# A change to a kernel

A Trainium2 kernel in raw Bass for eight cores. Each change is traced through the code before it is run; then its result is given, and at the end why.

## The inputs

From the reference program:

~~~python
kernel_name = 'mk_conv_preact_d2_conv_nchw256_b1e158'
_drawn_inputs = setup_inputs
def setup_inputs(seed: int = 0):
    np.random.seed(seed)
    _w = jnp.asarray
    def _rec_inputs():
        import jax
        import jax.numpy as jnp
        _gk = jax.random.key(seed)
        x = -0.000125 + 0.9999 * jax.random.normal(jax.random.fold_in(_gk, 1), (8, 256, 128, 128), jnp.float32)
        return x
    x = _rec_inputs()
    def _L0_conv_setup():
        import jax, jax.numpy as jnp
        import numpy as np
        HEADS = 4
        DIM_HEAD = 32
        EPS = 1e-05
        key = jax.random.key(seed)
        ks = jax.random.split(key, 4)
        B, dim, H, W = (8, 256, 128, 128)
        hidden = HEADS * DIM_HEAD
        x = jax.random.normal(ks[0], (B, dim, H, W), dtype=jnp.float32)
        qkv_w = jax.random.normal(ks[1], (3 * hidden, dim), dtype=jnp.float32) * (1.0 / np.sqrt(dim))
        conv_w = jax.random.normal(ks[2], (dim, hidden), dtype=jnp.float32) * (1.0 / np.sqrt(hidden))
        conv_b = jax.random.normal(ks[3], (dim,), dtype=jnp.float32) * 0.01
        gamma = jnp.ones((dim,), dtype=jnp.float32)
        beta = jnp.zeros((dim,), dtype=jnp.float32)
        return {'x': x, 'qkv_w': qkv_w, 'conv_w': conv_w, 'conv_b': conv_b, 'gamma': gamma, 'beta': beta}
    _L0_conv_all = _L0_conv_setup()
    _L0_conv_in = {k: v for k, v in _L0_conv_all.items() if k in ('qkv_w', 'conv_w', 'conv_b', 'gamma', 'beta', )}
    del _L0_conv_all
    def _L1_conv_setup():
        import jax, jax.numpy as jnp
        import numpy as np
        key = jax.random.key(seed)
        k1, k2, k3, k4 = jax.random.split(key, 4)
        B, C, O, H, W = (32, 256, 256, 56, 56)
        HID = max(C // 16, 8)
        x = jax.random.normal(k1, (B, C, H, W), dtype=jnp.float32)
        w_conv = jax.random.normal(k2, (O, C, 1, 1), dtype=jnp.float32) / np.sqrt(C)
        w_se1 = jax.random.normal(k3, (HID, C), dtype=jnp.float32) / np.sqrt(C)
        w_se_out = jax.random.normal(k4, (O * C, HID), dtype=jnp.float32) / np.sqrt(HID)
        return {'x': x, 'w_conv': w_conv, 'w_se1': w_se1, 'w_se_out': w_se_out}
    _L1_conv_all = _L1_conv_setup()
    _L1_conv_in = {k: v for k, v in _L1_conv_all.items() if k in ('w_conv', 'w_se1', 'w_se_out', )}
    del _L1_conv_all
    return {
        "x": x,
        "L0_conv_qkv_w": _L0_conv_in["qkv_w"],
        "L0_conv_conv_w": _L0_conv_in["conv_w"],
        "L0_conv_conv_b": _L0_conv_in["conv_b"],
        "L0_conv_gamma": _L0_conv_in["gamma"],
        "L0_conv_beta": _L0_conv_in["beta"],
        "L1_conv_w_conv": _L1_conv_in["w_conv"],
        "L1_conv_w_se1": _L1_conv_in["w_se1"],
        "L1_conv_w_se_out": _L1_conv_in["w_se_out"],
    }
def setup_inputs(seed=0):
    import zlib
    import numpy as np
    out = dict(_drawn_inputs(seed))
    spreads = {'L0_conv_gamma': (1.0, 0.6), 'L0_conv_beta': (0.0, 0.1)}
    factors = {'L0_conv_qkv_w': 8.0, 'L0_conv_conv_w': 8.0, 'L0_conv_conv_b': 8.0}
    for name, (base, spread) in spreads.items():
        noise = np.random.default_rng([zlib.crc32(name.encode()), seed]).standard_normal(out[name].shape)
        drawn = base * np.exp(spread * noise) if base else spread * noise
        out[name] = jnp.asarray(drawn.astype(out[name].dtype))
    for name, factor in factors.items():
        out[name] = (out[name] * factor).astype(out[name].dtype)
    return out
~~~

## The kernel

This version passes the check below. Parts that the changes do not touch are left out, as marked.

~~~python
import concourse.bass as bass
from concourse import mybir
from contextlib import ExitStack
F32 = mybir.dt.float32
F32R = mybir.dt.float32r
BF16 = mybir.dt.bfloat16
ALU = mybir.AluOpType
ACT = mybir.ActivationFunctionType
AXX = mybir.AxisListType.X
P = 128
HEADS, DH = 4, 32
HID = HEADS * DH
GC = 8
# ... lines 14 to 19 stand in the diff
    NCH = x.shape[0]
    NH = x.shape[2]
    N = NCH * T
    C = NH * P
    J = se1_t.shape[2]
    S1C = C + 2
    JS = P // J
# ... lines 27 to 31 left out
    with ctx:
        def sb(name, shape, dtype=F32):
            return ctx.enter_context(nc.sbuf_tensor(name, shape, dtype))
        def sem(name):
            return ctx.enter_context(nc.semaphore(name))
        x_sb = sb("x_sb", [P, NCH, NH, T])
        ident = sb("ident", [P, P])
        ones = sb("ones", [P, 2 * NT])
        spots = sb("spots", [P, P])
        group = sb("group", [P, P])
        headmask = sb("headmask", [P, P])
        wide = sb("wide", [P, NH * 3 * HID + NH * P])
        wT = wide[:, 0:NH * 3 * HID].rearrange("p (h o) -> p h o", h=NH)
        sT = wide[:, NH * 3 * HID:].rearrange("p (h c) -> p h c", h=NH)
        WB = wT[:, :, 0:C]
        wqk = sb("wqk", [P, 2, NH, 2 * HID], F32R)
        MThl = wqk[:, :, :, :].rearrange("p s h o -> p (s h o)")[:, 0:2 * C].rearrange("p (s c) -> p s c", s=2)
        convT = sb("convT", [P, C])
        w1T = sb("w1T", [P, NH, C])
        se1T = sb("se1T", [P, NH, J])
        vecs = sb("vecs", [P, 3, NH])
# ... lines 53 to 58 stand in the diff
        qc = work[:, 6 * T:8 * T].rearrange("p (u n) -> p u n", u=2)
        e_hl = sb("e_hl", [P, NT, 2, P], F32R)
        WS = e_hl[:, :, :, :].rearrange("p t s c -> p (t s c)").rearrange("p (s h o) -> p s h o", s=2, h=NH)
        xhl = sb("xhl", [P, 2, 2, NH, T], F32R)
        qhl = sb("qhl", [P, 2, 2 * T], F32R)
        qhl_tok = qhl[:, :, :].rearrange("p u (t s c) -> p u t s c", t=NT, s=2)
# ... lines 65 to 74 stand in the diff
        alpha = sb("alpha", [P, 2])
        acc = sb("acc", [P, S1C])
        k_sum = sb("k_sum", [P, 1])
# ... lines 78 to 84 stand in the diff
        gram_q = sb("gram_q", [P, HID])
        mu = sb("mu", [P, 2])
        bn = sb("bn", [P, NH, NCH, 6])
        mv = sb("mv", [P, 2, NH, 2])
        meanx = sb("meanx", [P, NH])
        MOST = NCH - 10
        SIDE = [MOST + 2 * n for n in range(3)]
        side_mean, side_sq, side_dev, side_dd, side_d = (ctxm[:, n * len(SIDE):(n + 1) * len(SIDE)] for n in range(5))
        side_shift = ctxm[:, 32:34]
        MORE = MOST / (NCH - MOST)
        sm = sb("sm", [P, 22, NH])
        (DEV, SVAR, RR, NB, DELTA, D2, VB, RS, A, TT, CC, SQS, AD, MEAN1, VAR1, DEV1, S1, R1,
         VEC, DD, NM, MR) = (sm[:, n, :] for n in range(22))
# ... lines 98 to 103 stand in the diff
        DV, NADSQ, ADSQ, DEVSQ, MEANX = NM, SVAR, D2, DEV, VAR1
        hid = convT[:, 0:4]
        sq_all = convT[:, 4:4 + NH * PAIRS].rearrange("p (n h) -> p h n", h=NH)
        sq_cols = [convT[:, 4 + NH * n:4 + NH * (n + 1)] for n in range(PAIRS)]
        sq_half = convT[:, 4 + NH * PAIRS:5 + NH * PAIRS]
# ... lines 109 to 115 stand in the diff
        raw_slots = [work[:, 2 * w * T:2 * (w + 1) * T].rearrange("p (c n) -> p c n", c=2) for w in (3, 0, 1)]
        raw_slots = [xt[:, 0, :].rearrange("p (c n) -> p c n", c=2), raw_slots[0],
                     xt[:, 1, :].rearrange("p (c n) -> p c n", c=2)] + raw_slots[1:]
        raw_slot = [n % 5 for n in range(PAIRS)]
        raw_use = [raw_slot[:n + 1].count(raw_slot[n]) for n in range(PAIRS)]
# ... lines 121 to 127 stand in the diff
        x1_first = xt_flat[:, 0:4 * T].rearrange("p (s h n) -> p s h n", s=2, h=NH)
        PS = ctx.enter_context(nc.psum_tensor("PS", [P, 8, T], F32))
        ps_k = [PS[:, 0, :], PS[:, 7, :]]
        ps_qc, ps_qt, ps_eT, ps_qT = PS[:, 1, :], PS[:, 2, :], PS[:, 3, :], PS[:, 4, :]
        ps_S, ps_gram = PS[:, 5, 0:S1C], PS[:, 6, 0:2 * HID]
        mix_ring = [PS[:, 2 * n:2 * n + 2, :] for n in range(4)]
        ring = [PS[:, n, :] for n in (4, 5, 6, 7)]
        ps_sT, ps_ctx = [PS[:, 3, 0:P], PS[:, 2, 0:P]], PS[:, 3, C:C + P]
        ps_mt, ps_gm = PS[:, 5, 0:C], PS[:, 3, 0:C]
        ps_wb = [PS[:, 2, 0:C], PS[:, 3, 0:C]]
        ps_gmean1, ps_dev1, ps_hid, ps_const = PS[:, 0, 0:NH], PS[:, 0, 8:8 + NH], PS[:, 0, 16:17], PS[:, 0, 24:24 + NH]
        ps_gvar1 = PS[:, 1, 0:NH]
        def final(n, o, cols):
# ... lines 141 to 148 stand in the diff
        se_bounced, se_in = sem("se_bounced"), [sem(f"se_in{h}") for h in range(NH)]
        pool_step, consts = sem("pool_step"), sem("consts")
# ... lines 151 to 158 stand in the diff
        k_ps, negmax_ready, ek_ready, alpha_ready = (sem(n) for n in ("k_ps", "negmax_ready", "ek_ready", "alpha_ready"))
        eT_ps, eh_ready, el_ready, S_ps, acc_done = (sem(n) for n in ("eT_ps", "eh_ready", "el_ready", "S_ps", "acc_done"))
        xth_ready, xtl_ready = sem("xth_ready"), sem("xtl_ready")
        qc_ps, qc_sb, qt_ps, q_shift = (sem(n) for n in ("qc_ps", "qc_sb", "qt_ps", "q_shift"))
        q_exp, q_inv, qn_ready, qh_ready, ql_ready = (sem(n) for n in ("q_exp", "q_inv", "qn_ready", "qh_ready", "ql_ready"))
        qT_ps, qT_sb, gram_ps = sem("qT_ps"), sem("qT_sb"), sem("gram_ps")
        q_st = [sem(f"q_st{u}") for u in range(2)]
        sT_ps, sT_act, sT_dve, ctx_ps, ctxm_ready, mt_ps = (
            sem(n) for n in ("sT_ps", "sT_act", "sT_dve", "ctx_ps", "ctxm_ready", "mt_ps"))
        mth_ready, mtl_ready, mt_ready = (sem(n) for n in ("mth_ready", "mtl_ready", "mt_ready"))
        gram_ready, mu_ready, gm_ps, ymean_ps, pz_ready, yvar_ps, yvar_ready, a_ready = (
# ... lines 170 to 175 left out
        se1r_ready, hidden_ps, hidden_exp, weights_ready = (sem(n) for n in ("se1r_ready", "hidden_ps", "hidden_exp", "weights_ready"))
        wb_ps, wb_ready, wsh_ready, ws_ready, const_ps = (
            sem(n) for n in ("wb_ps", "wb_ready", "wsh_ready", "ws_ready", "const_ps"))
        x1f_ready, x1h_ready, x1l_pool, x1l_dve, x1_used = (sem(n) for n in ("x1f_ready", "x1h_ready", "x1l_pool", "x1l_dve", "x1_used"))
        stored = sem("stored")
# ... lines 181 to 183 left out
        LAST = ((0, slice(0, T)), (1, slice(0, T // 2)), (1, slice(T // 2, T)))
        block = ctx.enter_context(nc.Block())
        def mix_high_ready(engine, n):
            engine.wait_ge(q_in[raw_slot[n]], 16 * raw_use[n])
# ... lines 188 to 198 stand in the diff
                sp.dma_start(x_sb[:, c:c + size, :, :].rearrange("p c h n -> p c (h n)"),
                             x[c:c + size].rearrange("c p h n -> p c (h n)")).then_inc(x_in[n], 16)
                if n == 1:
                    sp.dma_start(wT[:, :, :], qkv_t).then_inc(wqk_in, 16)
            for h in range(NH):
                sp.dma_start(x_sb[:, NCH - 1, h, :], x[NCH - 1, :, h, :]).then_inc(x_last[h], 16)
# ... lines 205 to 212 left out
            def load_queries(n):
                if n >= 5:
                    sp.wait_ge(mixl_ready, n - 4)
                sp.dma_start(q_raw[n], q_dram[2 * n:2 * n + 2].rearrange("c p n -> p c n"))\
                  .then_inc(q_in[raw_slot[n]], 16)
            def load_se(h, k):
                js = slice(k * (J // SE_PIECES), (k + 1) * (J // SE_PIECES))
                dst = se_0 if h == 0 else xt[:, :, :].rearrange("p u c -> p (u c)").rearrange("p (j o) -> p j o", j=J // 2)
# ... lines 221 to 230 left out
            sp.dma_start(se_dram, se_w[1][:, 0:J // 2, :]).then_inc(se_bounced, 16)
# ... lines 232 to 236 left out
            for u in range(2):
                sp.wait_ge(q_st[u], 16 * (NCH // 2 - 2))
            sp.wait_ge(xtl_ready, NCH - 1)
# ... lines 240 to 251 stand in the diff
            for u in range(2):
                sp.wait_ge(q_st[u], 16 * (NCH // 2))
            sp.wait_ge(se_bounced, 16)
            sp.wait_ge(qc_ps, NCH)
            for n in range(5, PAIRS):
                load_queries(n)
                if n == 8:
                    sp.dma_start(se_1[0], se_dram).then_inc(se_in[1], 16)
# ... lines 260 to 272 left out
        def _(pool):
# ... lines 274 to 302 left out
            step(gp.tensor_tensor(side_dev, side_mean, bn[:, 1, 0, 1:2].to_broadcast([P, len(SIDE)]), ALU.subtract))
            step(gp.tensor_tensor(side_dd, side_dev, side_dev, ALU.mult))
            step(gp.tensor_scalar(side_d, side_dd, T / 2.0, None, ALU.mult))
            step(gp.tensor_tensor(halves[:, :, :, 2], side_sq[:, :, None].to_broadcast([P, len(SIDE), 4]),
                                  side_d[:, :, None].to_broadcast([P, len(SIDE), 4]), ALU.subtract))
            step(gp.tensor_copy(halves[:, :, :, 1], side_mean[:, :, None].to_broadcast([P, len(SIDE), 4])))
# ... lines 309 to 319 stand in the diff
                q4 = q_sb[:, u, :, :].rearrange("p (t e) d -> p t e d", e=HEADS)
                gp.tensor_tensor(q4, q4, qinv[:, u, :].rearrange("p (t e) -> p t e", e=HEADS)[:, :, :, None]
                                 .to_broadcast([P, NT, HEADS, DH]), ALU.mult).then_inc(qn_ready, 1)
            def low_q(g):
                pool.wait_ge(qh_ready, g + 1)
                gp.tensor_tensor(qhl_tok[:, g % 2, :, 1, :], q_tok[:, g % 2, :, :], qhl_tok[:, g % 2, :, 0, :].bitcast(F32),
                                 ALU.subtract).then_inc(ql_ready, 1)
            low_tokens(0)
            for g in range(NCH - 2):
# ... lines 329 to 339 stand in the diff
            def mix_low(n):
                if n < 3:
                    pool.wait_ge(mixh_act, n + 1)
                elif n % 2 == 0:
# ... lines 344 to 346 left out
                gp.tensor_tensor(q_pairs[n][:, :, 1, :], q_raw[n],
                                 q_pairs[n][:, :, 0, :].bitcast(F32), ALU.subtract).then_inc(mixl_ready, 1)
# ... lines 349 to 362 left out
            step(gp.tensor_tensor(CC, TT, A, ALU.mult))
            step(gp.tensor_tensor(CC, CC, vecs[:, 2, :], ALU.add))
            gp.tensor_tensor(MEAN1, CC, MEANX, ALU.add).then_inc(mean1_ready, 1)
            pool.wait_ge(se1_in, 16)
            gp.tensor_copy(se1R[:, :, :].rearrange("p h (j i) -> p (h j) i", i=JS),
                           se1T[:, :, :].rearrange("p h j -> p (h j)")[:, :, None].to_broadcast([P, NH * J, JS])).then_inc(se1r_ready, 1)
            pool.wait_ge(ring_full, NH * (PAIRS - 2))
# ... lines 370 to 379 stand in the diff
                low(1, h)
            for n in range(2, NCH):
                low(n, 0)
        @block.scalar
        def _(act):
# ... lines 385 to 391 stand in the diff
                    act.wait_ge(qc_ps, g - 1)
                sc.activation(xhl[:, g % 2, 0, :, :], x_sb[:, g, :, :], ACT.Copy).then_inc(xh_ready, 1)
            act.wait_ge(x_in[0], 16)
            for g in range(2):
                high(g)
            act.wait_ge(shift_ready, 1)
            for n, c in enumerate(SIDE):
# ... lines 399 to 405 left out
                sc.activation(side_out[:, 2 * n + 1, :, :], x_sb[:, c:c + 2, 1, :], ACT.Square, scale=-0.5,
                              bias=side_shift[:, 0:1], accum_out=side_sq[:, n:n + 1]).then_inc(side_sums, 1)
# ... lines 408 to 412 left out
            for w in (1, 0):
                cols = slice(w * HID, (w + 1) * HID)
                for h in range(NH):
                    sc.activation(wqk[:, 0, h, cols], wT[:, h, cols], ACT.Copy, scale=RR[:, h:h + 1]).then_inc(wh_ready, 1)
            def exp_k(g):
                u = g % 2
                act.wait_ge(negmax_ready, g + 1)
                if g >= 2:
                    act.wait_ge(eT_ps, g - 1)
                sc.activation(e_k[:, u, :], ps_k[u], ACT.Exp, bias=shifts[:, (g + 1) % 3, 0:1],
                              accum_out=k_sum[:, :] if g == NCH - 1 else None).then_inc(ek_ready, 1)
            def rescale(g):
                u = g % 2
                if g >= 2:
                    act.wait_ge(acc_done, g - 1)
                sc.activation(alpha[:, u:u + 1], shifts[:, g % 3, 0:1], ACT.Exp, scale=-1.0,
# ... lines 429 to 446 stand in the diff
                    act.wait_ge(qt_ps, g - 1)
                sc.activation(qc[:, g % 2, :], ps_qc, ACT.Identity, bias=qbias[:, 0:1]).then_inc(qc_sb, 1)
            def exp_q(g):
                act.wait_ge(q_shift, g + 1)
                sc.activation(q_sb[:, g % 2, :, :], q_sb[:, g % 2, :, :], ACT.Exp).then_inc(q_exp, 1)
            def high_q(g):
                act.wait_ge(qn_ready, g + 1)
                if g >= 2:
                    act.wait_ge(gram_ps, g - 1)
                sc.activation(qhl_tok[:, g % 2, :, 0, :], q_tok[:, g % 2, :, :], ACT.Copy).then_inc(qh_ready, 1)
            def copy_qT(g):
                act.wait_ge(qT_ps, g + 1)
                if g >= 2:
                    act.wait_ge(q_st[g % 2], 16 * (g // 2))
                sc.activation(qT[:, g % 2, :], ps_qT, ACT.Copy, accum_out=qs[:, g:g + 1]).then_inc(qT_sb, 1)
# ... lines 462 to 464 left out
            for g in range(NCH - 1):
                if g >= 1:
                    copy_eT(g - 1)
                if g >= 2:
                    high_q(g - 2)
                    exp_q(g - 1)
                    copy_qT(g - 2)
                exp_k(g)
                if g == 0:
# ... lines 474 to 507 stand in the diff
            sc.activation(RS, VB, ACT.Ln).then_inc(ylog_ready, 1)
            act.wait_ge(ylog_ready, 1)
            sc.activation(RS, RS, ACT.Exp, scale=-0.5).then_inc(ypow_ready, 1)
            def squares(n, h):
# ... lines 512 to 514 left out
                sc.activation(scratch[h], x_sb[:, 2 * n:2 * n + 2, h, :], ACT.Square,
                              scale=float(N) ** -0.5, bias=NB[:, h:h + 1], accum_out=sq_cols[n][:, h:h + 1]).then_inc(sq_done, 1)
# ... lines 517 to 524 left out
            for c, col in enumerate((sq_cols[PAIRS - 1][:, 1:2], sq_half)):
                act.wait_ge(ring_used, NH * PAIRS + c)
                sc.activation(scratch[1][:, c, :], x_sb[:, NCH - 2 + c, 1, :], ACT.Square,
                              scale=float(N) ** -0.5, bias=NB[:, 1:2], accum_out=col).then_inc(sq_done, 1)
# ... lines 529 to 531 left out
            sc.activation(R1, S1, ACT.Exp, scale=-0.5).then_inc(r1_ready, 1)
            act.wait_ge(r1_ready, 1)
            def high_mixed(n):
                for h in range(NH):
                    if n == 1:
                        act.wait_ge(ring_full, MIXED)
                    elif n == 2:
                        act.wait_ge(wb_ps, NH)
                    elif h == 0:
# ... lines 541 to 550 stand in the diff
            for n in range(2, NCH):
                high_mixed(n)
        @block.tensor
        def _(pe):
            mm = nc.tensor.matmul
            transpose = nc.tensor.transpose
            pe.wait_ge(consts, 1)
            def warm(n, dst=ps_k[0]):
                for _ in range(n):
                    mm(dst[:, 0:P], ident[:, :], ident[:, :], start=True, stop=True)
# ... lines 561 to 594 left out
            def tokens_of(dst, src):
                for t in range(NT):
                    last = transpose(dst[:, t * P:(t + 1) * P], src[:, t * P:(t + 1) * P], ident[:, :])
                return last
            def transpose_k(g):
                pe.wait_ge(ek_ready, g + 1)
                if g >= 1:
                    pe.wait_ge(el_ready, g)
                tokens_of(ps_eT, e_k[:, g % 2, :]).then_inc(eT_ps, 1)
# ... lines 604 to 608 left out
            def transpose_back(g):
                pe.wait_ge(qn_ready, g + 1)
                if g >= 1:
                    pe.wait_ge(qT_sb, g)
                for t in range(NT):
                    last = transpose(ps_qT[:, t * P:(t + 1) * P], q_tok[:, g % 2, t, :], ident[:, :])
                last.then_inc(qT_ps, 1)
            def product_S(g):
                pe.wait_ge(el_ready, g + 1)
# ... lines 618 to 641 stand in the diff
                if g >= 2:
                    transpose_k(g - 1)
                product_k(g)
                if g == 0:
                    pe.wait_ge(mr_ready, 1)
                    for h in range(NH):
                        ins = mm(ps_qbias, wT[:, h, 0:HID], MR[:, h:h + 1], start=(h == 0), stop=(h == NH - 1))
                    ins.then_inc(qbias_ps, 1)
                if g >= 2:
                    transpose_back(g - 2)
                if g == 1:
# ... lines 653 to 695 stand in the diff
                    if n >= 2:
                        pe.wait_ge(ring_used, NH * (n - 2) + h + 1)
                    for c in range(2):
                        for m, (a, b) in enumerate(PARTS):
                            last = mm(mix_ring[n % 2 * NH + h][:, c, :], MThl[:, a, h * P:(h + 1) * P],
                                      q_pairs[n][:, c, b, :], start=(m == 0), stop=(m == len(PARTS) - 1))
                        if c == 1 or (n, h) == (PAIRS - 1, NH - 1):
# ... lines 703 to 720 stand in the diff
                if n == 1:
                    pe.wait_ge(yvar_ready, 1)
# ... lines 723 to 725 left out
            mm(ps_gmean1, group[:, :], MEAN1, start=True, stop=True).then_inc(gmean1_ps, 1)
# ... lines 727 to 740 left out
            mm(ps_gvar1[:, 1:2], group[:, :], sq_half, start=False, stop=True).then_inc(gvar1_ps, 1)
            warm(3, ring[3])
            pe.wait_ge(se1r_ready, 1)
            pe.wait_ge(dev1_ready, 1)
            for h in range(NH):
# ... lines 746 to 762 stand in the diff
                if n == NCH - 1:
                    order = [(h, o, cols) for o, cols in LAST for h in range(NH)]
                for h, o, cols in order:
# ... lines 766 to 772 left out
                    for m, (a, b) in enumerate(PARTS):
                        last = mm(final(n, o, cols), WS[:, a, h, o * P:(o + 1) * P], parts[:, b, h, cols],
# ... lines 775 to 787 left out
        def _(dve):
# ... lines 789 to 871 left out
            def sums_q(g):
# ... lines 873 to 875 left out
                dve.drain()
                if g >= 2:
                    dve.wait_ge(qn_ready, g - 1)
                v_.reciprocal(qinv[:, u, :], qsum[:, :]).then_inc(q_inv, 1)
            def accumulate(g):
                u = g % 2
                dve.wait_ge(S_ps, g + 1)
                dve.wait_ge(alpha_ready, g + 1)
                v_.scalar_tensor_tensor(acc[:, :], acc[:, :], alpha[:, u:u + 1], ps_S, ALU.mult, ALU.add)\
# ... lines 885 to 892 stand in the diff
                maximum_k(g)
                if g == 1:
# ... lines 895 to 906 left out
            low_e(NCH - 2)
            sums_q(NCH - 2)
            dve.wait_ge(qt_ps, NCH)
# ... lines 910 to 916 stand in the diff
            v_.tensor_tensor(q_sb[:, (NCH - 1) % 2, :, :].rearrange("p (t e) d -> p t e d", e=HEADS), q4,
                             qm4[:, :, :, None].to_broadcast([P, NT, HEADS, DH]), ALU.subtract).then_inc(q_shift, 1)
            accumulate(NCH - 2)
            sums_q(NCH - 1)
            dve.wait_ge(S_ps, NCH)
# ... lines 922 to 955 stand in the diff
            v_.tensor_tensor(D2, ps_ymean, DELTA, ALU.mult)
            dve.drain()
            v_.tensor_scalar(VAR1, D2, EPS, None, ALU.subtract)
            dve.drain()
            dve.wait_ge(yvar_ps, 1)
            for h in range(NH):
                ins = v_.tensor_scalar(VB[:, h:h + 1], ps_yvar[:, h:h + 1], VAR1[:, h:h + 1], EPS, ALU.subtract, ALU.max)
            ins.then_inc(yvar_ready, 1)
# ... lines 964 to 984 left out
            v_.tensor_tensor(DEVSQ, ps_dev1, DEV1, ALU.mult).then_inc(vec1_ready, 1)
            dve.wait_ge(sq_done, NH * (PAIRS - 2))
            v_.tensor_reduce(SQS, sq_all[:, :, 0:PAIRS - 2], axis=AXX, op=ALU.add).then_inc(sqs_ready, 1)
            dve.wait_ge(r1_ready, 1)
            v_.tensor_tensor(DV, DEV1, R1, ALU.mult).then_inc(dev1_ready, 1)
            v_.tensor_tensor(VEC, VEC, R1, ALU.mult)
            dve.wait_ge(hidden_exp, 1)
            v_.tensor_scalar(hid[:, 1:2], hid[:, 0:1], 1.0, None, ALU.add)
            v_.tensor_copy(hid[:, 2:3], ps_hid)
# ... lines 994 to 1002 stand in the diff
                                        WS[:, 0, h, :].bitcast(F32), ALU.mult, ALU.subtract).then_inc(ws_ready, 1)
            for h in range(NH):
                v_.tensor_copy(WB[:, h, :], ps_wb[h]).then_inc(wb_ready, 1)
# ... lines 1006 to 1013 stand in the diff
                    dve.drain()
                for k, (o, cols) in enumerate(LAST if n == NCH - 1 else [(o, slice(0, T)) for o in range(NH)]):
                    dve.wait_ge(ring_full, MIXED + NH * n + k + 1)
                    v_.scalar_tensor_tensor(x_sb[:, n, o, cols], final(n, o, cols), DD[:, o:o + 1], x_sb[:, n, o, cols],
                                            ALU.add, ALU.add).then_inc(ring_used, 1)
def kernel(x, L0_conv_qkv_w, L0_conv_conv_w, L0_conv_conv_b, L0_conv_gamma, L0_conv_beta,
# ... lines 1020 to 1024 left out
    B, C, H, W = x.shape
    N, NH = H * W, C // P
    NCH = N // T
# ... lines 1028 to 1030 left out
    J = np.asarray(L1_conv_w_se1).shape[0]
    weights = {
# ... lines 1033 to 1047 left out
    ins = [nc.dram_tensor(name, a.shape, mybir.dt.from_np(a.dtype), kind="ExternalInput").ap()
           for name, a in maps[0].items()]
# ... lines 1050 to 1054 left out
~~~

## The check

Each version is built for the chip and then run in the instruction-level simulator with its race detector on. The run must end, and the outputs must be finite and agree with the reference within bounds. A version can fail by a data race, a semaphore race, a deadlock, NaN or inf, wrong values, a read of memory that it has not written, or a refusal by the build. The simulator fills memory that was never written with NaN and refuses most reads of bytes that still belong to an earlier tile.

## Change 1, to the kernel above

~~~diff
--- before.py
+++ after.py
@@ -14,6 +14,7 @@
 T = 512
 NT = T // P
 EPS = 1e-5
+LN_EXP_SET = 6
 BIG = 3.0e38
 PARTS = ((0, 0), (0, 1), (1, 0))
 def block_program(nc, x, x_tok, qkv_t, conv_t, vecs_in, w1_t, se1_t, se_w, out):
@@ -53,6 +54,7 @@
         work = sb("work", [P, 8 * T])
         side_out = work[:, :].bitcast(BF16).rearrange("p (s c n) -> p s c n", c=2, n=T)
         e_k = work[:, 0:2 * T].rearrange("p (u n) -> p u n", u=2)
+        e_tok = e_k[:, NCH % 2, :].rearrange("p (t c) -> p t c", t=NT)
         q_sb = work[:, 2 * T:4 * T].rearrange("p (u a d) -> p u a d", u=2, d=DH)
         q_tok = work[:, 2 * T:4 * T].rearrange("p (u t c) -> p u t c", u=2, t=NT)
         qT = work[:, 4 * T:6 * T].rearrange("p (u n) -> p u n", u=2)
@@ -65,10 +67,6 @@
         xt = sb("xt", [P, 2, NT * C])
         xt_v = xt[:, :, :].rearrange("p u (t c) -> p u t c", t=NT)
         xt_hl = sb("xt_hl", [P, NT, S1C + C], F32R)
-        x0_flat = xhl[:, 0, :, :, :].rearrange("p s h n -> p (s h n)")
-        xt_last = [x0_flat[:, s * NT * C:(s + 1) * NT * C].rearrange("p (t c) -> p t c", t=NT) for s in range(2)]
-        e_last = xhl[:, 1, :, :, :].rearrange("p s h n -> p (s h n)")[:, 0:NT * 2 * P].rearrange("p (t s c) -> p t s c", t=NT, s=2)
-        e_of = [e_hl] * (NCH - 1) + [e_last]
         qm = sb("qm", [P, NT * HEADS])
         qsum = sb("qsum", [P, NT * HEADS])
         shifts = sb("shifts", [P, 3, 2])
@@ -78,7 +76,7 @@
         sinv = sb("sinv", [P, 1])
         qbias = sb("qbias", [P, 1])
         eps = sb("eps", [P, 1])
-        vbm = sb("vbm", [P, P])
+        vbias = sb("vbias", [P, P])
         ctxm = sb("ctxm", [P, P])
         MT = sb("MT", [P, C])
         gram = sb("gram", [P, 2 * HID])
@@ -98,6 +96,7 @@
         DEVS, D2S, VS = (sm[:, n:n + 2, :] for n in (0, 4, 6))
         pz = bn[:, :, :, :].rearrange("p h c s -> p (h c s)")[:, 0:C]
         spread = pz[:, :].rearrange("p (h c) -> p h c", h=NH)
+        z_diag = gram[:, HID:2 * HID]
         bn_rest = bn[:, :, :, :].rearrange("p h c s -> p (h c s)")[:, C:]
         qs = bn_rest[:, 0:NCH]
         qinv = bn_rest[:, NCH:NCH + 2 * NT * HEADS].rearrange("p (u a) -> p u a", u=2)
@@ -109,7 +108,7 @@
         se1R = gram[:, :].rearrange("p (h m) -> p h m", h=NH)
         weights = sT[:, 1, :]
         xt_flat = xt_hl[:, :, :].rearrange("p t c -> p (t c)")
-        pair_slots = [xhl[:, 1, :, :, :],
+        pair_slots = [xhl[:, 0, :, :, :],
                       xt_flat[:, 0:4 * T].rearrange("p (c s n) -> p c s n", c=2, s=2),
                       qhl[:, :, :].rearrange("p c (s n) -> p c s n", s=2)]
         q_pairs = [pair_slots[n % 3] for n in range(PAIRS)]
@@ -121,7 +120,7 @@
         q_raw = [raw_slots[raw_slot[n]] for n in range(PAIRS)]
         scratch = [wide[:, h * T:(h + 1) * T].bitcast(BF16).rearrange("p (c n) -> p c n", c=2) for h in range(NH)]
         se_0 = work[:, :].rearrange("p (j o) -> p j o", j=J)
-        se_1 = [xhl[:, 0, :, :, :].rearrange("p s h n -> p (s h n)").bitcast(F32).rearrange("p (j o) -> p j o", j=J // 2),
+        se_1 = [xhl[:, 1, :, :, :].rearrange("p s h n -> p (s h n)").bitcast(F32).rearrange("p (j o) -> p j o", j=J // 2),
                 xt[:, :, :].rearrange("p u c -> p (u c)").rearrange("p (j o) -> p j o", j=J // 2)]
         def se_sb(h, j):
             return se_0[:, j, :] if h == 0 else se_1[j // (J // 2)][:, j % (J // 2), :]
@@ -141,8 +140,7 @@
             return (PS[:, 3, :] if cols.start else ring[n % 2 * NH + o])[:, cols]
         ps_gmean, ps_gvar = (PS[:, 4, n:n + NH] for n in (0, 8))
         ps_ymean, ps_yvar = PS[:, 4, 64:64 + NH], PS[:, 6, 2 * HID:2 * HID + NH]
-        ps_ctxm = PS[:, 7, 0:P]
-        ps_qbias, ps_vbias = PS[:, 4, 0:1], PS[:, 0, P:2 * P]
+        ps_qbias, ps_vbias = PS[:, 4, 0:1], PS[:, 5, 0:P]
         x_in = [sem(f"x_in{n}") for n in range(len(pieces))]
         x_last = [sem(f"x_last{h}") for h in range(NH)]
         wqk_in, wc_in, w1_in, se1_in, vec_in = (sem(n) for n in ("wqk_in", "wc_in", "w1_in", "se1_in", "vec_in"))
@@ -151,8 +149,9 @@
         shift_seen, shift_ready, side_sums, side_ready = (sem(n) for n in ("shift_seen", "shift_ready", "side_sums", "side_ready"))
         xmost_ready, xstat_ready, xmean_ps, xvar_ready, xgvar_ps = (sem(n) for n in ("xmost_ready", "xstat_ready", "xmean_ps", "xvar_ready", "xgvar_ps"))
         xdev_ready, wh_ready, wl_ready = (sem(n) for n in ("xdev_ready", "wh_ready", "wl_ready"))
-        mr_ready, spread_ready, qbias_ps, qbias_ready, vbias_ps, vbm_ready = (
-            sem(n) for n in ("mr_ready", "spread_ready", "qbias_ps", "qbias_ready", "vbias_ps", "vbm_ready"))
+        mr_ready, spread_ready, qbias_ps, qbias_ready, vbias_ps, vbias_ready = (
+            sem(n) for n in ("mr_ready", "spread_ready", "qbias_ps", "qbias_ready", "vbias_ps", "vbias_ready"))
+        etok_ready, ksum_ready, zdiag_ready = sem("etok_ready"), sem("ksum_ready"), sem("zdiag_ready")
         xlog_ready, ylog_ready, ypow_ready, log1_ready = (sem(n) for n in ("xlog_ready", "ylog_ready", "ypow_ready", "log1_ready"))
         xt_in = [sem(f"xt_in{u}") for u in range(2)]
         xh_ready, xl_ready = sem("xh_ready"), sem("xl_ready")
@@ -188,11 +187,11 @@
             if n >= 3:
                 engine.wait_ge(ring_full, NH * (n - 2))
             elif n == 0:
-                engine.wait_ge(S_ps, NCH)
+                engine.wait_ge(qc_ps, NCH - 1)
             elif n == 1:
                 engine.wait_ge(S_ps, NCH - 1)
             else:
-                engine.wait_ge(gram_ps, NCH)
+                engine.wait_ge(gram_ps, NCH - 1)
         @block.sync
         def _(sp):
             for n, (c, size) in enumerate(pieces):
@@ -240,12 +239,11 @@
             load_queries(0)
             sp.wait_ge(qt_ps, NCH)
             load_queries(1)
-            sp.wait_ge(xtl_ready, NCH)
+            sp.wait_ge(S_ps, NCH)
             load_queries(2)
+            load_queries(3)
             spill(NCH - 2)
-            sp.wait_ge(eT_ps, NCH)
-            load_queries(3)
-            sp.wait_ge(ql_ready, NCH)
+            sp.wait_ge(gram_ps, NCH)
             sp.wait_ge(qT_ps, NCH)
             load_queries(4)
             spill(NCH - 1)
@@ -309,11 +307,8 @@
             pool.sem_inc(side_ready, 1)
             def low_tokens(g):
                 pool.wait_ge(xth_ready, g + 1)
-                if g < NCH - 1:
-                    low, high = xt_hl[:, :, S1C:S1C + C], xt_hl[:, :, 0:C]
-                else:
-                    low, high = xt_last[1], xt_last[0]
-                gp.tensor_tensor(low, xt_v[:, g % 2, :, :], high.bitcast(F32), ALU.subtract).then_inc(xtl_ready, 1)
+                gp.tensor_tensor(xt_hl[:, :, S1C:S1C + C], xt_v[:, g % 2, :, :], xt_hl[:, :, 0:C].bitcast(F32),
+                                 ALU.subtract).then_inc(xtl_ready, 1)
             def scale_q(g):
                 u = g % 2
                 pool.wait_ge(q_inv, g + 1)
@@ -329,11 +324,9 @@
                 scale_q(g)
                 low_tokens(g + 1)
                 low_q(g)
-            low_tokens(NCH - 1)
             scale_q(NCH - 2)
             low_q(NCH - 2)
             scale_q(NCH - 1)
-            pool.wait_ge(ql_ready, NCH)
             def mix_high(n):
                 mix_high_ready(pool, n)
                 gp.tensor_copy(q_pairs[n][:, :, 0, :], q_raw[n]).then_inc(mixh_pool, 1)
@@ -370,10 +363,10 @@
             step(gp.tensor_copy(x1_first[:, 0, :, :], x_sb[:, 0, :, :]))
             gp.tensor_tensor(x1_first[:, 1, :, :], x_sb[:, 0, :, :], x1_first[:, 0, :, :].bitcast(F32),
                              ALU.subtract).then_inc(x1f_ready, 1)
-            pool.wait_ge(weights_ready, P // (4 * JS))
+            pool.wait_ge(weights_ready, 1)
             def low(n, h):
                 pool.wait_ge(x1h_ready, NH * (n - 1) + h + 1)
-                b = n % 2
+                b = (n + 1) % 2
                 gp.tensor_tensor(xhl[:, b, 1, h, :], x_sb[:, n, h, :], xhl[:, b, 0, h, :].bitcast(F32),
                                  ALU.subtract).then_inc(x1l_pool, 1)
             for h in range(NH):
@@ -385,7 +378,9 @@
             sc = nc.scalar
             act.wait_ge(wqk_in, 16)
             act.wait_ge(consts, 1)
-            sc.activation(sinv[:, :], ones[:, 0:1], ACT.Ln)
+            sc.add_instruction(mybir.InstLoadActFuncSet(name=nc.get_next_instruction_name(), act_func_set_id=LN_EXP_SET,
+                                                        ins=[], outs=[]))
+            sc.activation(sinv[:, :], ones[:, 0:1], ACT.Exp)
             sc.activation(xt_hl[:, :, C:S1C], ones[:, 0:NT * (S1C - C)].rearrange("p (t c) -> p t c", t=NT), ACT.Copy)
             def high(g):
                 if g >= 2:
@@ -429,18 +424,14 @@
                               bias=shifts[:, (g + 1) % 3, 0:1]).then_inc(alpha_ready, 1)
             def copy_eT(g):
                 act.wait_ge(eT_ps, g + 1)
-                if g == NCH - 1:
-                    act.wait_ge(qc_ps, NCH)
-                elif g >= 1:
+                if g >= 1:
                     act.wait_ge(S_ps, g)
-                sc.activation(e_of[g][:, :, 0, :], ps_eT.rearrange("p (t c) -> p t c", t=NT), ACT.Copy).then_inc(eh_ready, 1)
+                sc.activation(e_hl[:, :, 0, :], ps_eT.rearrange("p (t c) -> p t c", t=NT), ACT.Copy).then_inc(eh_ready, 1)
             def high_tokens(g):
                 act.wait_ge(xt_in[g % 2], 16 * (g // 2 + 1))
-                if g == NCH - 1:
-                    act.wait_ge(qc_ps, NCH - 1)
-                elif g >= 1:
+                if g >= 1:
                     act.wait_ge(S_ps, g)
-                sc.activation(xt_last[0] if g == NCH - 1 else xt_hl[:, :, 0:C], xt_v[:, g % 2, :, :], ACT.Copy).then_inc(xth_ready, 1)
+                sc.activation(xt_hl[:, :, 0:C], xt_v[:, g % 2, :, :], ACT.Copy).then_inc(xth_ready, 1)
             def copy_qc(g):
                 act.wait_ge(qc_ps, g + 1)
                 if g >= 2:
@@ -474,34 +465,42 @@
                     act.wait_ge(qbias_ready, 1)
                 copy_qc(g)
                 rescale(g)
+                if g == 0:
+                    act.wait_ge(vbias_ps, 1)
+                    sc.activation(vbias[:, :], ps_vbias, ACT.Copy).then_inc(vbias_ready, 1)
                 if g == 1:
                     exp_q(0)
                 if g >= 1:
                     high_tokens(g)
                 if g + 2 < NCH:
                     high(g + 2)
-            high_tokens(NCH - 1)
             copy_eT(NCH - 2)
+            high_q(NCH - 3)
             exp_q(NCH - 2)
             exp_k(NCH - 1)
             copy_qc(NCH - 1)
-            high_q(NCH - 3)
-            copy_eT(NCH - 1)
+            act.wait_ge(eT_ps, NCH)
+            sc.activation(e_tok, ps_eT.rearrange("p (t c) -> p t c", t=NT), ACT.Copy).then_inc(etok_ready, 1)
+            rescale(NCH - 1)
             copy_qT(NCH - 3)
-            rescale(NCH - 1)
             high_q(NCH - 2)
             exp_q(NCH - 1)
-            copy_qT(NCH - 2)
+            last_alpha = alpha[:, (NCH - 1) % 2:(NCH - 1) % 2 + 1]
+            act.wait_ge(acc_done, NCH - 1)
+            act.wait_ge(alpha_ready, NCH)
+            sc.activation(k_sum[:, :], acc[:, C:C + 1], ACT.Identity, scale=last_alpha, bias=k_sum[:, 0:1]).then_inc(ksum_ready, 1)
+            act.wait_ge(ksum_ready, 1)
+            sc.activation(z_diag, ident[:, :], ACT.Copy, scale=k_sum[:, 0:1]).then_inc(zdiag_ready, 1)
             def mix_high(n):
                 mix_high_ready(act, n)
                 sc.activation(q_pairs[n][:, :, 0, :], q_raw[n], ACT.Copy).then_inc(mixh_act, 1)
             mix_high(0)
             act.wait_ge(sT_ps, 1)
             sc.activation(sT[:, 0, :], ps_sT[0], ACT.Copy, scale=RR[:, 0:1]).then_inc(sT_act, 1)
-            high_q(NCH - 1)
-            copy_qT(NCH - 1)
+            copy_qT(NCH - 2)
             act.wait_ge(mt_ps, 1)
             sc.activation(MT[:, :], ps_mt, ACT.Copy).then_inc(mt_ready, 1)
+            copy_qT(NCH - 1)
             sc.activation(MThl[:, 0, :], ps_mt, ACT.Copy).then_inc(mth_ready, 1)
             mix_high(1)
             act.wait_ge(yvar_ready, 1)
@@ -541,10 +540,10 @@
                         act.wait_ge(x1_used, n - 2)
                     else:
                         act.wait_ge(ring_full, MIXED + NH * (n - 1))
-                    sc.activation(xhl[:, n % 2, 0, h, :], x_sb[:, n, h, :], ACT.Copy).then_inc(x1h_ready, 1)
-            high_mixed(1)
+                    sc.activation(xhl[:, (n + 1) % 2, 0, h, :], x_sb[:, n, h, :], ACT.Copy).then_inc(x1h_ready, 1)
             act.wait_ge(hidden_ps, 1)
             sc.activation(hid[:, 0:1], ps_hid, ACT.Exp, scale=-1.0).then_inc(hidden_exp, 1)
+            high_mixed(1)
             for h in range(NH):
                 act.wait_ge(wb_ps, h + 1)
                 sc.activation(WS[:, 0, h, :], ps_wb[h], ACT.Copy, scale=R1[:, h:h + 1]).then_inc(wsh_ready, 1)
@@ -618,24 +617,20 @@
                 pe.wait_ge(xtl_ready, g + 1)
                 if g >= 1:
                     pe.wait_ge(acc_done, g)
-                dst, e = ps_S, e_of[g]
-                if g == NCH - 1:
-                    dst = ps_S[:, 0:C]
+                if g == 0:
+                    pe.wait_ge(vbias_ready, 1)
                 for t in range(NT):
-                    if g == NCH - 1:
-                        high, low = xt_last[0][:, t, :], xt_last[1][:, t, :]
-                    else:
-                        high, low = xt_hl[:, t, 0:S1C], xt_hl[:, t, S1C:S1C + C]
-                    mm(dst, e[:, t, 0, :], high, start=(t == 0), stop=False)
-                    mm(ps_S[:, 0:C], e[:, t, 0, :], low, start=False, stop=False)
-                    last = mm(dst, e[:, t, 1, :], high, start=False, stop=(t == NT - 1))
+                    high, low = xt_hl[:, t, 0:S1C], xt_hl[:, t, S1C:S1C + C]
+                    mm(ps_S, e_hl[:, t, 0, :], high, start=(t == 0), stop=False)
+                    mm(ps_S[:, 0:C], e_hl[:, t, 0, :], low, start=False, stop=False)
+                    last = mm(ps_S, e_hl[:, t, 1, :], high, start=False, stop=(t == NT - 1))
                 last.then_inc(S_ps, 1)
             def gram_matrix(g):
                 pe.wait_ge(ql_ready, g + 1)
                 for t in range(NT):
                     last = mm(ps_gram, qhl_tok[:, g % 2, t, 0, :],
                               qhl_tok[:, g % 2, t, :, :].rearrange("p s c -> p (s c)"),
-                              start=(g == 0 and t == 0), stop=(g == NCH - 1 and t == NT - 1))
+                              start=(g == 0 and t == 0), stop=False)
                 last.then_inc(gram_ps, 1)
             warm(3)
             for g in range(NCH - 1):
@@ -653,43 +648,55 @@
                     transpose_k(0)
                     transpose_q(0)
                 product_q(g)
+                if g == 0:
+                    pe.wait_ge(spread_ready, 1)
+                    for h in range(NH):
+                        ins = mm(ps_vbias, spread[:, h, :], wT[:, h, 2 * HID:3 * HID], start=(h == 0), stop=(h == NH - 1))
+                    ins.then_inc(vbias_ps, 1)
                 if g >= 1:
                     product_S(g - 1)
                 if g >= 2:
                     gram_matrix(g - 2)
                 if g >= 1:
                     transpose_q(g)
+            transpose_k(NCH - 2)
             product_k(NCH - 1)
-            transpose_k(NCH - 2)
             product_q(NCH - 1)
             transpose_back(NCH - 3)
             transpose_k(NCH - 1)
+            gram_matrix(NCH - 3)
             transpose_q(NCH - 1)
             product_S(NCH - 2)
-            product_S(NCH - 1)
-            pe.wait_ge(spread_ready, 1)
-            for h in range(NH):
-                ins = mm(ps_vbias, spread[:, h, :], wT[:, h, 2 * HID:3 * HID], start=(h == 0), stop=(h == NH - 1))
-            ins.then_inc(vbias_ps, 1)
-            gram_matrix(NCH - 3)
+            pe.wait_ge(etok_ready, 1)
+            pe.wait_ge(xt_in[(NCH - 1) % 2], 16 * (NCH // 2))
+            pe.wait_ge(acc_done, NCH - 1)
+            for t in range(NT):
+                ins = mm(ps_S[:, 0:C], e_tok[:, t, :], xt_v[:, (NCH - 1) % 2, t, :], start=(t == 0), stop=(t == NT - 1))
+            ins.then_inc(S_ps, 1)
             transpose_back(NCH - 2)
+            pe.wait_ge(q_shift, NCH)
             pe.wait_ge(acc_done, NCH)
             for h in range(NH):
                 ins = transpose(ps_sT[h], acc[:, h * P:(h + 1) * P], ident[:, :])
             ins.then_inc(sT_ps, 1)
-            pe.wait_ge(wc_in, 16)
-            pe.wait_ge(vbm_ready, 1)
-            mm(ps_mt, vbm[:, :], convT[:, :], start=True, stop=False)
             gram_matrix(NCH - 2)
+            pe.wait_ge(vbias_ready, 1)
+            pe.wait_ge(zdiag_ready, 1)
+            mm(ps_ctx, z_diag, vbias[:, :], start=True, stop=False)
             pe.wait_ge(sT_act, 1)
             pe.wait_ge(sT_dve, 1)
             for h in range(NH):
-                ins = mm(ps_ctx, sT[:, h, :], wT[:, h, 2 * HID:3 * HID], start=(h == 0), stop=(h == NH - 1))
+                ins = mm(ps_ctx, sT[:, h, :], wT[:, h, 2 * HID:3 * HID], start=False, stop=(h == NH - 1))
             ins.then_inc(ctx_ps, 1)
+            pe.wait_ge(qn_ready, NCH)
+            for t in range(NT):
+                last_q = q_tok[:, (NCH - 1) % 2, t, :]
+                ins = mm(ps_gram[:, 0:HID], last_q, last_q, start=False, stop=(t == NT - 1))
+            ins.then_inc(gram_ps, 1)
+            pe.wait_ge(wc_in, 16)
+            pe.wait_ge(ctxm_ready, 1)
+            mm(ps_mt, ctxm[:, :], convT[:, :], start=True, stop=True).then_inc(mt_ps, 1)
             transpose_back(NCH - 1)
-            pe.wait_ge(ctxm_ready, 1)
-            mm(ps_mt, ctxm[:, :], convT[:, :], start=False, stop=True).then_inc(mt_ps, 1)
-            gram_matrix(NCH - 1)
             def mixed(n):
                 pe.wait_ge(mixl_ready, n + 1)
                 for h in range(NH):
@@ -703,18 +710,17 @@
                             last.then_inc(ring_full, 1)
             pe.wait_ge(qc_sb, NCH)
             pe.wait_ge(q_shift, NCH)
-            warm(2)
             pe.wait_ge(mt_ready, 1)
             pe.wait_ge(gram_ready, 1)
             mm(ps_gm, gram_q[:, :], MT[:, :], start=True, stop=True).then_inc(gm_ps, 1)
+            pe.wait_ge(pz_ready, 1)
+            for h in range(NH):
+                ins = mm(ps_yvar[:, h:h + 1], pz[:, h * P:(h + 1) * P], ones[:, 0:1], start=True, stop=True)
+            ins.then_inc(yvar_ps, 1)
             pe.wait_ge(mu_ready, 1)
             for h in range(NH):
                 ins = mm(ps_ymean[:, h:h + 1], MT[:, h * P:(h + 1) * P], mu[:, 1:2], start=True, stop=True)
             ins.then_inc(ymean_ps, 1)
-            pe.wait_ge(pz_ready, 1)
-            for h in range(NH):
-                ins = mm(ps_yvar[:, h:h + 1], pz[:, h * P:(h + 1) * P], ones[:, 0:1], start=True, stop=True)
-            ins.then_inc(yvar_ps, 1)
             for n in range(PAIRS):
                 if n == 0:
                     pe.wait_ge(mtl_ready, 1)
@@ -746,17 +752,16 @@
                 ins = mm(ps_hid, se1R[:, h, :], DV[:, h:h + 1], start=(h == 0), stop=(h == NH - 1))
             ins.then_inc(hidden_ps, 1)
             warm(4, ring[3])
+            pe.wait_ge(weights_ready, 1)
             for h in range(NH):
                 pe.wait_ge(se_in[h], SE_IN[h])
                 for v in range(P // (4 * JS)):
-                    if h == 0:
-                        pe.wait_ge(weights_ready, v + 1)
                     for q in range(4):
                         ins = mm(ps_wb[h][32 * q:32 * (q + 1), :], weights[:, 32 * v:32 * (v + 1)],
                                  se_sb(h, 4 * q + v), start=False, stop=(v == 3))
                 ins.then_inc(wb_ps, 1)
             for n in range(NCH):
-                parts = x1_first if n == 0 else xhl[:, n % 2, :, :, :]
+                parts = x1_first if n == 0 else xhl[:, (n + 1) % 2, :, :, :]
                 for o in range(NH):
                     pe.wait_ge(ring_used, MIXED + NH * (n - 2) + o + 1)
                 order = [(h, o, slice(0, T)) for h in range(NH) for o in range(NH)]
@@ -885,8 +890,8 @@
                   .then_inc(acc_done, 1)
             def low_e(g):
                 dve.wait_ge(eh_ready, g + 1)
-                v_.tensor_tensor(e_of[g][:, :, 1, :], ps_eT.rearrange("p (t c) -> p t c", t=NT),
-                                 e_of[g][:, :, 0, :].bitcast(F32), ALU.subtract).then_inc(el_ready, 1)
+                v_.tensor_tensor(e_hl[:, :, 1, :], ps_eT.rearrange("p (t c) -> p t c", t=NT),
+                                 e_hl[:, :, 0, :].bitcast(F32), ALU.subtract).then_inc(el_ready, 1)
             for g in range(NCH - 1):
                 if g >= 1:
                     low_e(g - 1)
@@ -910,7 +915,6 @@
             q4 = ps_qt.rearrange("p (t e d) -> p t e d", t=NT, d=DH)
             qm4 = qm[:, :].rearrange("p (t e) -> p t e", e=HEADS)
             v_.tensor_reduce(qm4, q4, axis=AXX, op=ALU.max)
-            low_e(NCH - 1)
             dve.drain()
             dve.wait_ge(qT_ps, NCH - 2)
             dve.wait_ge(ql_ready, NCH - 2)
@@ -922,34 +926,27 @@
             dve.wait_ge(alpha_ready, NCH)
             last_alpha = alpha[:, (NCH - 1) % 2:(NCH - 1) % 2 + 1]
             v_.scalar_tensor_tensor(acc[:, 0:C], acc[:, 0:C], last_alpha, ps_S[:, 0:C], ALU.mult, ALU.add).then_inc(acc_done, 1)
-            v_.scalar_tensor_tensor(k_sum[:, :], acc[:, C:C + 1], last_alpha, k_sum[:, :], ALU.mult, ALU.add)
-            dve.wait_ge(vbias_ps, 1)
-            v_.tensor_tensor(vbm[:, :], ps_vbias, headmask[:, :], ALU.mult).then_inc(vbm_ready, 1)
-            dve.drain()
+            dve.wait_ge(ksum_ready, 1)
             v_.reciprocal(sinv[:, :], k_sum[:, :])
             dve.wait_ge(sT_ps, 1)
             v_.tensor_scalar(sT[:, 1, :], ps_sT[1], RR[:, 1:2], None, ALU.mult).then_inc(sT_dve, 1)
             dve.drain()
             dve.wait_ge(ctx_ps, 1)
             v_.scalar_tensor_tensor(ctxm[:, :], ps_ctx, sinv[:, 0:1], headmask[:, :], ALU.mult, ALU.mult).then_inc(ctxm_ready, 1)
-            u = (NCH - 1) % 2
-            dve.wait_ge(qh_ready, NCH)
-            v_.tensor_tensor(qhl_tok[:, u, :, 1, :], q_tok[:, u, :, :], qhl_tok[:, u, :, 0, :].bitcast(F32),
-                             ALU.subtract).then_inc(ql_ready, 1)
             dve.wait_ge(gram_ps, NCH)
             v_.tensor_copy(gram[:, 0:HID], ps_gram[:, 0:HID])
             dve.drain()
             v_.scalar_tensor_tensor(gram_q[:, :], ps_gram[:, HID:2 * HID], 2.0, gram[:, 0:HID], ALU.mult, ALU.add)\
               .then_inc(gram_ready, 1)
+            dve.wait_ge(vec_in, 16)
+            dve.wait_ge(gm_ps, 1)
+            v_.scalar_tensor_tensor(pz[:, :], ps_gm, 1.0 / N, MT[:, :], ALU.mult, ALU.mult).then_inc(pz_ready, 1)
             dve.wait_ge(qT_sb, NCH)
             v_.tensor_reduce(mu[:, 0:1], qs[:, :], axis=AXX, op=ALU.add)
             dve.drain()
             v_.tensor_scalar(mu[:, 1:2], mu[:, 0:1], 1.0 / N, None, ALU.mult).then_inc(mu_ready, 1)
             dve.wait_ge(mth_ready, 1)
             v_.tensor_tensor(MThl[:, 1, :], ps_mt, MThl[:, 0, :].bitcast(F32), ALU.subtract).then_inc(mtl_ready, 1)
-            dve.wait_ge(vec_in, 16)
-            dve.wait_ge(gm_ps, 1)
-            v_.scalar_tensor_tensor(pz[:, :], ps_gm, 1.0 / N, MT[:, :], ALU.mult, ALU.mult).then_inc(pz_ready, 1)
             dve.wait_ge(ymean_ps, 1)
             v_.tensor_copy(DELTA, ps_ymean)
             dve.drain()
@@ -994,9 +991,7 @@
             dve.drain()
             v_.reciprocal(hid[:, 3:4], hid[:, 1:2])
             dve.drain()
-            for v in range(P // (4 * JS)):
-                cols = slice(32 * v, 32 * (v + 1))
-                v_.tensor_scalar(weights[:, cols], spots[:, cols], hid[:, 2:3], hid[:, 3:4], ALU.mult, ALU.mult).then_inc(weights_ready, 1)
+            v_.tensor_scalar(weights, spots[:, :], hid[:, 2:3], hid[:, 3:4], ALU.mult, ALU.mult).then_inc(weights_ready, 1)
             for h in range(NH):
                 dve.wait_ge(wsh_ready, h + 1)
                 v_.scalar_tensor_tensor(WS[:, 1, h, :], ps_wb[h], R1[:, h:h + 1],
@@ -1006,8 +1001,8 @@
             for n in range(NCH):
                 if 2 <= n + 1 < NCH:
                     dve.wait_ge(x1h_ready, NH * (n + 1))
-                    v_.tensor_tensor(xhl[:, (n + 1) % 2, 1, 1, :], x_sb[:, n + 1, 1, :],
-                                     xhl[:, (n + 1) % 2, 0, 1, :].bitcast(F32), ALU.subtract).then_inc(x1l_dve, 1)
+                    v_.tensor_tensor(xhl[:, n % 2, 1, 1, :], x_sb[:, n + 1, 1, :],
+                                     xhl[:, n % 2, 0, 1, :].bitcast(F32), ALU.subtract).then_inc(x1l_dve, 1)
                 if n == 0:
                     dve.wait_ge(const_ps, 1)
                     v_.tensor_tensor(DD, CC, ps_const, ALU.add)
~~~

### Trace

Sizes: N = 128·128, T = 512, so NCH = 32, NH = 2, C = 256, S1C = 258, NT = 4, J = 16, JS = 8, PAIRS = 16.

1. The diff in order.
- `LN_EXP_SET`; an `InstLoadActFuncSet` and an `Exp` replace the warm `Ln`.
- `e_tok` is slot 0 of `e_k`; `xt_last`, `e_last`, `e_of` go away.
- `vbm` becomes `vbias`; `z_diag` is `gram[:, 128:256]`.
- `pair_slots[0]` moves to `xhl` slot 0, `se_1[0]` to slot 1; chunk n of the final phase uses slot (n+1)%2.
- `ps_vbias` moves from bank 0 to bank 5; `ps_ctxm` goes away.
- New semaphores `vbias_ready`, `etok_ready`, `ksum_ready`, `zdiag_ready`.
- `mix_high_ready` and the SP waits before the query loads change.
- Pool loses `low_tokens(31)` and a wait; `weights_ready` now counts to 1.
- ACT: vbias copy at g = 0, a new tail, `k_sum` and `z_diag`; `hidden_exp` moves ahead of `high_mixed(1)`.
- PE: vbias products at g = 0, last S and gram products in plain fp32, a z product into `ps_ctx`, yvar ahead of ymean.
- DVE: no `low_e(31)`, no last low q; pz is earlier, weights are one instruction.

2. Is `e_tok` free when written? g = 31 uses `e_k` slot 1 and g = 30 slot 0. ACT runs `act.wait_ge(eT_ps, NCH)` first; `transpose_k(30)` read slot 0 and comes earlier. `transpose_k(31)` waits `el_ready` 31, so DVE has finished with bank 3 from g = 30. PE waits `etok_ready` before reading. Operands are [128,128] and [128,256] fp32 into 256 columns of bank 5, which is legal. Raw slot 3 overlays `e_k`, but `load_queries(3)` follows `sp.wait_ge(S_ps, NCH)`.

3. Token counts: Pool does `low_tokens(0)` and then g+1 for g = 0..29, so `xtl_ready` ends at 31. SP waits for NCH-1 = 31. The last S product reads `xt_v` slot 1 directly after `xt_in[1]` reaches 16·16, and query load 2, which overwrites that slot, waits S_ps 32. These agree.

4. Gram: `gram_matrix` runs for 0..28 in the loop, then 29 and 30, giving 31 increments; the direct product gives the 32nd. It adds q^T q to columns 0:128 only, so gram_q = hh + 2hl still includes chunk 31 correctly. `mix_high(2)` needs `qhl` free, and 31 is enough because chunk 31 never enters `qhl`. Query load 4 over `q_sb` waits gram_ps 32 and qT_ps 32.

5. Slot swap: chunk 30 is the last user of `xhl` slot 0 as x, and `mix_high(0)` waits qc_ps 31. Pair 15 (15%3 = 0) reads slot 0, and `high_mixed(1)` writes slot 0 after `ring_full` MIXED. `se_1[0]` in slot 1 loads after qc_ps 32; `high_mixed(2)` writes slot 1 after `wb_ps` NH. DVE for chunk n+1 uses n%2 = (n+2)%2. Pool, ACT, PE and DVE agree.

6. Can the new tail deadlock? ACT: copy_eT(30) wants eT_ps 31, from PE's `transpose_k(30)`, now ahead of product_k(31). exp_k(31) wants negmax 32, after product_k(31). high_q(29) feeds low_q(29), then gram(29), then transpose_q(31), then q_shift 32, then exp_q(31). `acc_done` 31 comes from `accumulate(30)`, needing S_ps 31 and alpha 31, both earlier. SP's S_ps 32 precedes spill(30), and no wait behind S_ps 32 needs that spill: copy_qT(30) and (31) need 15 completed spills per slot, of chunks up to 29. No cycle appears in the printed lines.

7. The vbias products at g = 0 wait `spread_ready`. If its increment stood behind DVE's `if g == 1:`, PE would block ACT, which would block `low_e(0)`. The writer of `spread` is in left-out lines, so nothing is concluded. In bank 5, product_S(0) waits `vbias_ready`, which closes the reuse.

8. `k_sum`: ACT reads `acc[:, C:C+1]` after acc_done 31, while DVE's last update writes only columns 0:256. The accumulated `k_sum` from exp_k(31) is complete, because `eT_ps` 32 follows PE's wait on `ek_ready` 32. `z_diag` waits `ksum_ready`, and DVE's reciprocal waits it too. DVE writes only `gram[:, 0:HID]` meanwhile. Algebra: (S·Wv + k_sum·vbias)·sinv·mask equals the old masked ctx plus masked vbias, so values hold.

9. Now bank 3. `ps_sT` is `[PS[:, 3, 0:P], PS[:, 2, 0:P]]` and `ps_ctx` is `PS[:, 3, C:C+P]`: both the first sT block and ctx sit in bank 3. PE transposes into it and increments `sT_ps`. ACT then does `act.wait_ge(sT_ps, 1)` and reads `ps_sT[0]` on all 128 partitions, incrementing `sT_act`. On PE, after `sT_ps`: gram_matrix(30), wait `vbias_ready`, wait `zdiag_ready`, then `mm(ps_ctx, z_diag, vbias[:, :], start=True, stop=False)`. Only after that comes `pe.wait_ge(sT_act, 1)`.

Does any wait before the product imply that the ACT read finished? `zdiag_ready` is incremented ahead of `mix_high(0)`, which is ahead of the read. `vbias_ready` dates from g = 0. gram(30) needs ql_ready 31, from Pool's low_q(30), from ACT's high_q(30), again ahead of the read. Nothing orders the two. Columns are disjoint (0:128 against 256:384), but the Trainium skill (PSUM page) says a TensorE write and a ScalarE read in the same bank and quadrant collide even at disjoint columns, and must be guarded by bank. Before the change every ctx product stood behind `sT_act`, so that guard covered them.

10. Is the accumulation damaged as well? start=True clears bank 3's bits, not its data, so the sT bytes stay; the two wT products then add with start=False, with no other start in bank 3 between. Values would be right without the collision.

11. Remaining banks: gm in bank 3 follows `mt_ready`, hence ctxm. yvar in bank 6 follows pz, which follows DVE's gram reads. ymean in bank 4 follows `mu_ready`, hence copy_qT(31). mixed(0) in banks 0 to 3 follows yvar_ps and `mtl_ready`; mixed(1) follows yvar_ready. The weights write is a [128,128] AP with one increment, and both waits ask for 1.

12. Act set 6: whether this id holds Exp and Ln the Trainium skill does not say; left open.

13. Weighing: the one fault in printed lines is the z product into bank 3, unordered with ACT's read of `ps_sT[0]`. gram(30) stands between them only as time, which might keep them apart in a given run, so a pass remains possible. The unseen `spread_ready` writer is a lesser risk of deadlock. The forecast is a data race reported as a PSUM bank conflict.

Verdict before the run: it fails with a data race (chance of passing: 35 in 100).

### Result

The version failed with a data race.

~~~text
PsumBankConflict: PSUM bank conflict (core 0): Activation READ(PS) and the earlier PE WRITE(PS) both use PSUM bank 3, partitions 0-31, and nothing orders them: the earlier instruction is PE instruction #1294 and engine Activation is only synchronized with PE instructions through #1289.
Prior Instruction I-3477 :  PE Matmult wait:S[zdiag_ready]>=1 out=[dt.float32@PS_set+1792:[[4096, 128], [1, 128]]] in=[dt.float32@vbias_set:[[128, 128], [1, 128]], dt.float32@gram_set+128:[[256, 128], [1, 128]]] start_tensor_calc=True stop_tensor_calc=False tile_size=(128, 128) tile_position=(0, 0) 
Current Instruction I-1486 : ACT Activation wait:S[sT_ps]>=1 out=[dt.float32@wide_set+768:[[1024, 128], [1, 128]]] in=[dt.float32@PS_set+1536:[[4096, 128], [1, 128]], 0, dt.float32@sm_set+4:[[44, 128], [1, 1]], 0] func=ActivationFunctionType.Copy  update:S[sT_act]++1
~~~

## Trying a fix

Step 9 found this: PE instruction I-3477 writes `ps_ctx` at `PS` offset 1792, and ACT instruction I-1486 reads `ps_sT[0]` at 1536, both in bank 3. The `sT_act` wait must precede the z product; the other printed bank reuses are already ordered.

~~~diff
--- before.py
+++ after.py
@@ -683,6 +683,6 @@
             pe.wait_ge(vbias_ready, 1)
             pe.wait_ge(zdiag_ready, 1)
+            pe.wait_ge(sT_act, 1)
             mm(ps_ctx, z_diag, vbias[:, :], start=True, stop=False)
-            pe.wait_ge(sT_act, 1)
             pe.wait_ge(sT_dve, 1)
             for h in range(NH):
~~~

ACT increments `sT_act` on the read of `ps_sT[0]`, so the z product now starts after it. The product signals nothing, and PE already waited there before its next instruction, so no new cycle or count arises. The remaining risk is a fault hidden so far: the left-out writer of `spread`, activation set 6, or the tolerance. The run already passed the g = 0 part, which makes a deadlock there unlikely. Chance of passing: 86 in 100.

The patched version passed the check.

The run confirms the cause: with the `sT_act` wait first, the conflict is gone and no second fault shows. The patched version was not run on a chip. The patch cures the fault and keeps the change. It gives up only the z product's chance to overlap `mix_high(0)` and the `ps_sT[0]` copy on ACT. Moving ACT's `z_diag` instruction after that copy would likely also do.

## Why change 1 failed

The deciding rule is from the Trainium skill's PSUM page: two engines that access one bank and quadrant at the same time collide even at disjoint columns. Before the change every `ps_ctx` product stood behind `sT_act`, so a wait written for the operand `sT` also guarded bank 3. A chip is exposed too whenever the two accesses overlap: error status and wrong reads, by the same page (not run).

The trace in hindsight. Step 9 decided it: it put both tensors in one bank and showed that none of `vbias_ready`, `zdiag_ready` and `ql_ready` 31 depends on the read.

Step 13 is false where it says gram(30) "might keep them apart in a given run, so a pass remains possible". The message judges by synchronization, not by the time between; the chance given was therefore too high.

The counts of steps 3, 4 and 6 hold: `xtl_ready` 31, 31 gram increments plus one, 15 spills per slot. Steps 7 and 12 rested on left-out lines or on what set 6 holds. The patched version keeps both parts and passes, so in the simulator `spread_ready` does not deadlock and set 6 is accepted; what set 6 holds on a chip stays open.

To carry over. When a product is moved ahead of a wait, check which other tensors share its PSUM bank and a 32-partition quadrant, at any columns, and whether a remaining wait follows the last read or write of them by another engine.
